# A change to a kernel

A Trainium2 kernel in raw Bass. Each change is traced through the code before it is run; then its result is given, and at the end why.

## The inputs

From the reference program:

~~~python
kernel_name = 'mk_flamingo_gated_d2_seqx_r4_4aa9a5'
~~~

The reference program's inputs, by name, type and shape:

~~~text
x: float32 [16, 256, 256]
ctx_768: float32 [16, 256, 192]
mask_BxS2_bk0: bool [16, 256]
g_xattn: float32 [2]
g_ffn: float32 [2]
L0_xattn_ln_x_g: float32 [192]
L0_xattn_ln_x_b: float32 [192]
L0_xattn_ln_l_g: float32 [256]
L0_xattn_ln_l_b: float32 [256]
L0_xattn_qn_g: float32 [64]
L0_xattn_kn_g: float32 [64]
L0_xattn_Wq: float32 [256, 256]
L0_xattn_Wkv: float32 [512, 192]
L0_xattn_Wlkv: float32 [512, 256]
L0_xattn_Wo: float32 [256, 256]
L0_xattn_bo: float32 [256]
L0_ffn_Wg: float32 [8, 256]
L0_ffn_W1: float32 [8, 352, 256]
L0_ffn_W2: float32 [8, 352, 256]
L0_ffn_W3: float32 [8, 256, 352]
L0_ffn_Ws1: float32 [352, 256]
L0_ffn_Ws2: float32 [352, 256]
L0_ffn_Ws3: float32 [256, 352]
L1_xattn_Wq: float32 [256, 256]
L1_xattn_bq: float32 [256]
L1_xattn_Wk: float32 [192, 256]
L1_xattn_bk: float32 [256]
L1_xattn_Wv: float32 [192, 256]
L1_xattn_bv: float32 [256]
L1_ffn_w_red: float32 [256, 16]
L1_ffn_wg: float32 [8, 16]
L1_ffn_W1: float32 [8, 256, 512]
L1_ffn_b1: float32 [8, 512]
L1_ffn_W2: float32 [8, 512, 256]
L1_ffn_b2: float32 [8, 256]
~~~

## The kernel

This version passes the check below. Parts that the changes do not touch are left out, as marked.

~~~python
import numpy as np
import concourse.bass as bass
from concourse import mybir
from contextlib import ExitStack
F32 = mybir.dt.float32
F16 = mybir.dt.float16
I32 = mybir.dt.int32
U32 = mybir.dt.uint32
U8 = mybir.dt.uint8
ALU = mybir.AluOpType
ACT = mybir.ActivationFunctionType
AX = mybir.AxisListType
ds = bass.ds
P = 128
B, S, C = 16, 256, 256
DC = 192
H, D = 4, 64
T = S // P
KC = C // P
NT = B * T
NTOK = B * S
E = 8
# ... lines 23 to 36 left out
class Chain:
    def __init__(self, eng, sem, base=0):
        self.eng, self.sem, self.base, self.n = eng, sem, base, 0
    def link(self, ins):
        self.n += 1
        ins.then_inc(self.sem, 1)
        self.eng.wait_ge(self.sem, self.base + self.n)
    def mark(self, ins):
        self.n += 1
        ins.then_inc(self.sem, 1)
    def wait(self):
        self.eng.wait_ge(self.sem, self.base + self.n)
# ... lines 49 to 56 left out
def program(nc, a, out):
    root = ExitStack()
    with root:
# ... lines 60 to 74 left out
        g["headsel"] = sb("head_select", [P, 2])
# ... lines 76 to 129 left out
def phase_constants(nc, a, g):
    with ExitStack() as c:
        sem = lambda n: phase_semaphore(nc, g, n)
        filled, chosen, gates_in, gates_done = sem("c_filled"), sem("c_chosen"), sem("c_gates_in"), sem("c_gates_done")
        graw = c.enter_context(nc.sbuf_tensor("gates_raw", [P, 4], F32))
        with nc.Block() as block:
# ... lines 136 to 144 left out
            def _(v):
# ... lines 146 to 149 left out
                v.memset(g["headsel"][:], 0.0).then_inc(filled, 1)
                v.wait_ge(filled, 1)
                v.memset(g["headsel"][0:D, 0:1], 1.0)
                v.memset(g["headsel"][D:P, 1:2], 1.0)
# ... lines 154 to 167 left out
def split_weights(nc, g, name, pieces):
    with ExitStack() as c:
        sem = lambda n: phase_semaphore(nc, g, n)
# ... lines 171 to 222 left out
def count(value):
    return max(value, 0) if isinstance(value, int) else value
def within(i, n):
    return not isinstance(i, int) or 0 <= i < n
def over_batches(eng, first, step, last=B - 3, peeled=4):
    for n in range(first, peeled):
        step(n, n % 2)
    end = peeled + (last + 1 - peeled) // 2 * 2
    with eng.Fori(peeled, end - 1, 2) as n:
        step(n, 0)
        step(n + 1, 1)
    for n in range(end, B + 1):
        step(n, n % 2)
class Route:
    def __init__(self, nc, g, c, tag, K, SL, PR, RUN, rows, wg):
        self.nc, self.g, self.K, self.SL, self.PR, self.RUN, self.rows, self.wg = nc, g, K, SL, PR, RUN, rows, wg
        sb = lambda n, s, d=F32: c.enter_context(nc.sbuf_tensor(f"{tag}_{n}", s, d))
        sem = lambda n: phase_semaphore(nc, g, f"{tag}_{n}")
        self.mv = sb("mean_var", [P, T, 2])
        self.st = sb("stats", [P, T, 6])
        self.rstd = sb("rstd", [P, T])
# ... lines 244 to 248 left out
        self.oh = [sb(f"onehot{k}", [P, T, E]) for k in range(K)]
# ... lines 250 to 254 left out
        self.slf = sb("slot_f", [P, T, K])
        self.idx = [sb(f"slot_idx{p}", [P, K, T], I32) for p in range(2)]
# ... lines 257 to 265 left out
        self.exp_ready = sem("exp_ready")
        self.assigned_ready = sem("assigned_ready")
        self.prefix_ready = sem("prefix_ready")
        self.idx_ready = sem("idx_ready")
        self.scattered = [sem(f"scattered{p}") for p in range(2)]
        self.stored = [sem(f"stored{p}") for p in range(2)]
        self.step = sem("route_step")
        self.pool_step = sem("route_pool_step")
        self.steps = 29 if K == 2 else 20
        self.zsteps = 6
    def pool_rstd(self, pool, n):
        ch = Chain(pool, self.pool_step, n * 2)
        pool.wait_ge(self.stats_ready, n + 1)
        ch.link(pool.tensor_tensor(self.rstd[:], self.mv[:, :, 1], self.g["epst"][:, 0:T], ALU.add))
        ch.mark(pool.tensor_tensor(self.rstd[:], self.rstd[:], self.g["mhalf"][:, 0:T], ALU.pow))
        ch.wait()
        pool.sem_inc(self.rstd_ready, 1)
    def vector_stats(self, v, n, x, ch):
        v.sem_inc(self.g["carried_v"], 1)
# ... lines 285 to 287 left out
        v.sem_inc(self.g["carried_v"], 1)
# ... lines 289 to 291 left out
    def vector_z(self, v, n, p, x, shared):
        v.wait_ge(self.rstd_ready, n + 1)
        v.wait_ge(self.scattered[p], count((n - p) * (8 * self.K * T)))
# ... lines 295 to 315 left out
    def pe_prefix(self, pe, n, bank):
        pe.wait_ge(self.assigned_ready, n + 1)
        g = self.g
        pe.matmul(bank[:, 0, :], g["triu"][:], self.A[:, 0, :], start=True, stop=True)
        pe.matmul(bank[:, 1, :], g["triu"][:], self.A[:, 1, :], start=True, stop=False)
        pe.matmul(bank[:, 1, :], g["ones"][:], self.A[:, 0, :], start=False, stop=True)
        pe.matmul(bank[:, 2, :], g["ones"][:], self.A[:, 0, :], start=True, stop=False)
        pe.matmul(bank[:, 2, :], g["ones"][:], self.A[:, 1, :], start=False, stop=True).then_inc(self.prefix_ready, 1)
# ... lines 324 to 326 left out
    def vector_choose(self, v, n, p, logits, ch):
# ... lines 328 to 331 left out
        for k in range(self.K):
# ... lines 333 to 337 left out
            if k == 0 and self.K == 2:
                ch.link(v.scalar_tensor_tensor(self.work[:], self.oh[0][:], -BIG, self.L[:], ALU.mult, ALU.add))
                src = self.work
        if self.K == 2:
            ch.link(v.tensor_tensor(self.A[:], self.oh[0][:], self.oh[1][:], ALU.add))
        else:
            ch.link(v.tensor_copy(self.A[:], self.oh[0][:]))
        v.sem_inc(self.assigned_ready, 1)
        ch.mark(v.tensor_tensor(self.d[:, :, 0:E], self.L[:], bc(self.m[0][:]), ALU.subtract))
        ch.mark(v.tensor_tensor(self.d[:, :, E], self.m[self.K - 1][:], self.m[0][:], ALU.subtract))
        ch.wait()
        v.sem_inc(self.shifted_ready, 1)
    def vector_slots(self, v, n, p, prefix, ch):
        v.wait_ge(self.exp_ready, n + 1)
        ch.link(v.tensor_reduce(self.sum[:], self.ex[:, :, 0:E], AX.X, ALU.add))
        ch.link(v.reciprocal(self.sum[:], self.sum[:]))
        ch.mark(v.tensor_copy(self.PR[:, ds(n * T, T), 0], self.sum[:]))
        if self.K == 2:
            ch.mark(v.tensor_tensor(self.PR[:, ds(n * T, T), 1], self.sum[:], self.ex[:, :, E], ALU.mult))
        v.wait_ge(self.prefix_ready, n + 1)
        ch.link(v.tensor_tensor(self.pos[:], prefix[:, 0:T, :], self.RUN[:].unsqueeze(1).to_broadcast([P, T, E]), ALU.add))
        ch.mark(v.tensor_tensor(self.RUN[:], self.RUN[:], prefix[:, T, :], ALU.add))
        for k in range(self.K):
            ch.link(v.tensor_tensor(self.eq[:], self.oh[k][:], self.pos[:], ALU.mult))
            ch.link(v.tensor_reduce(self.slf[:, :, k], self.eq[:], AX.X, ALU.add))
        ch.mark(v.tensor_copy(self.SL[:, ds(n * T, T), :], self.slf[:]))
        ch.link(v.tensor_copy(self.idx[p][:].rearrange("p k t -> p t k"), self.slf[:]))
        v.sem_inc(self.idx_ready, 1)
        assert ch.n == self.steps, ch.n
    def pool_scatter(self, pool, n, p):
        pool.wait_ge(self.idx_ready, n + 1)
        pool.sem_inc(self.g["carried"], 1)
        for k in range(self.K):
            for t in range(T):
                pool.indirect_dma_start(self.rows, bass.IndirectOffsetOnAxis(ap=self.idx[p][:, k, t:t + 1], axis=0),
                                        self.z[p][:, t, :], None).then_inc(self.scattered[p], 16)
    def finish(self, eng, shared):
        for p in range(2):
            eng.wait_ge(self.scattered[p], (B // 2) * self.K * T * 16)
            if shared:
                eng.wait_ge(self.stored[p], (B // 2) * 16)
def phase_attn0(nc, a, g):
    NS1 = DC - P
    with ExitStack() as c:
        sb = lambda n, s, d=F32: c.enter_context(nc.sbuf_tensor(f"a0_{n}", s, d))
        pb = lambda n: c.enter_context(nc.psum_tensor(f"a0_{n}", [P, 512], F32))
        sem = lambda n: phase_semaphore(nc, g, f"a0_{n}")
        wq, wo = sb("wq", [P, KC, C]), sb("wo", [P, KC, C])
        wl, wc = sb("wlkv", [P, KC, 2 * C]), sb("wkv", [P, 2, 2 * C])
# ... lines 387 to 390 left out
        gains, gmax, gneg = sb("gain_rows", [P, 2, D]), sb("gain_bound", [P, 1]), sb("gain_products", [P, D])
# ... lines 392 to 396 left out
        lT, cT = sb("lat_cols", [P, KC, S]), sb("ctx_cols", [P, 2, S])
        qs, sq = sb("q_tokens", [P, T * H, D]), sb("q_squares", [P, T * H, D])
        qn = sb("q_norm", [P, T, C])
        ksq = sb("k_squares", [P, 2, 512])
# ... lines 401 to 405 left out
        va = [sb(f"v_ones{p}", [P, 4, H, D + 1]) for p in range(2)]
        pm = [sb(f"probs{i}", [P, 4, S]) for i in range(2)]
        rs = sb("o_rsum", [P, T, H])
        on = sb("o_norm", [P, T, C])
        onT = sb("o_cols", [P, KC, S])
        xo = sb("x_mid", [P, T, C])
        RB = [pb("front0"), pb("front1")]
        TA, TB = pb("tail_cols"), pb("tail_rows")
        SC = [pb("scores0"), pb("scores1")]
        O = [pb("out0"), pb("out1")]
        rt = Route(nc, g, c, "r0", 2, g["SL0"], g["PR0"], g["RUN0"], g["z0"], wg)
# ... lines 417 to 419 left out
        proj_ready, freed_act, freed_dve = sem("proj_ready"), sem("proj_freed_act"), sem("proj_freed_dve")
        s1_ksq, s1_ssq, s1_ssk, s1_ss, s1_rq, s1_rr = (sem(f"s1_{x}") for x in ("ksq", "ssq", "ssk", "ss", "rq", "rr"))
        KSUM = TB[:, 256:256 + 16]
        s1_qn, s1_qturned, s1_qT = (sem(f"s1_{x}") for x in ("qn", "qturned", "qT"))
        scores, exps, pv = sem("scores"), sem("exps"), sem("pv")
        s2_on, s2_turned, s2_cols, s2_wo = (sem(f"s2_{x}") for x in ("on", "turned", "cols", "wo"))
# ... lines 426 to 428 left out
        loads = [(wq[:], a["wq0"].rearrange("(k p) f -> p k f", p=P)), (wo[:], a["wo0"].rearrange("(k p) f -> p k f", p=P)),
                 (wl[:], a["wlkv0"].rearrange("(k p) f -> p k f", p=P)),
# ... lines 431 to 433 left out
                 (gains[:, 0, :], a["qn"].rearrange("(o n) -> o n", o=1).to_broadcast([P, D])),
                 (gains[:, 1, :], a["kn"].rearrange("(o n) -> o n", o=1).to_broadcast([P, D])),
                 (masku[:], a["mask"])]
        small = [(lng[:, k:k + 1], a["ln_l_g"][k * P:(k + 1) * P]) for k in range(KC)] + \
# ... lines 438 to 440 left out
                [(gqk[h * D:(h + 1) * D, :], a["qn"]) for h in range(2)] + [(knraw[h * D:(h + 1) * D, :], a["kn"]) for h in range(2)]
        small = [(dst, src.rearrange("(p o) -> p o", o=1)) for dst, src in small]
        n_consts = 16 * (len(loads) + len(small))
        with nc.Block() as block:
            @block.sync
            def _(sp):
# ... lines 447 to 453 left out
                def store(m, p):
                    sp.wait_ge(rt.z_ready, m + 1)
                    sp.dma_start(g["z0"][ds(m * S + SHARED, S), :].rearrange("(t p) c -> p t c", p=P), rt.z[p][:]).then_inc(rt.stored[p], 16)
                def step(n, q):
                    if within(n + 3, B):
                        load(n + 3, 1 - q)
                    if within(n - 1, B):
                        store(n - 1, 1 - q)
                over_batches(sp, -3, step, B - 4)
                rt.finish(sp, True)
            @block.gpsimd
            def _(pool):
                def rstd(m):
                    ch = Chain(pool, p1, m * P1)
# ... lines 468 to 475 left out
                    pool.sem_inc(s1_rstd, 1)
                    assert ch.n == P1, ch.n
                def squares(m, p):
                    pool.wait_ge(s1_ssk, count(m))
                    for i in range(2):
                        pool.wait_ge(freed_act, 3 * m + 2 + i)
                        ins = pool.tensor_tensor(ksq[:, i, :], kT[p][:, i, :], kT[p][:, i, :], ALU.mult)
                    ins.then_inc(s1_ksq, 1)
# ... lines 484 to 491 left out
                def step(n, q):
                    if within(n + 2, B):
                        rstd(n + 2)
                    if within(n - 1, B):
                        rt.pool_rstd(pool, n - 1)
                    if within(n + 1, B):
                        squares(n + 1, 1 - q)
                        q_scales(n + 1)
                        k_scales(n + 1, 1 - q)
                    if within(n - 1, B):
                        rt.pool_scatter(pool, n - 1, 1 - q)
                over_batches(pool, -2, step)
            @block.scalar
            def _(act):
                act.wait_ge(consts_ready, 1)
                def front_cols(m):
                    act.wait_ge(proj_ready, count(5 * m))
                    act.wait_ge(s1_turned, 2 * m + 1)
                    for k in range(KC):
                        ins = act.activation(lT[:, k, :], RB[0][:, k * S:(k + 1) * S], ACT.Identity, bias=lnb[:, k:k + 1], scale=lng[:, k:k + 1])
                    ins.then_inc(s1_cols, 1)
                    act.wait_ge(s1_turned, 2 * m + 2)
                    for k, (o, w) in enumerate(CTX_CHUNKS):
                        ins = act.activation(cT[0:w, k, :], RB[1][0:w, k * S:(k + 1) * S], ACT.Identity, bias=cnb[0:w, k:k + 1], scale=cng[0:w, k:k + 1])
                    ins.then_inc(s1_cols, 1)
                def front_qk(m, p):
                    act.wait_ge(s1_qn, count(m))
                    act.wait_ge(proj_ready, 5 * m + 1)
                    act.activation(qs[:].rearrange("p h d -> p (h d)"), RB[0][:], ACT.Copy).then_inc(freed_act, 1)
                    act.wait_ge(scores, count(8 * (m - 1)))
                    for i in range(2):
                        act.wait_ge(proj_ready, 5 * m + 2 + i)
                        act.activation(kT[p][:, i, :], RB[1 - i][:], ACT.Copy).then_inc(freed_act, 1)
                def front_q(m, p):
                    act.wait_ge(s1_qturned, m + 1)
                    act.activation(qT[p][:].rearrange("p k s -> p (k s)"), RB[1][:], ACT.Copy, scale=gqk[:, 0:1]).then_inc(s1_qT, 1)
                def head(m, p, h):
                    for jp in range(2):
                        if jp == 0:
                            act.wait_ge(pv, count(4 * m + h - 1) if h else count(4 * m))
                        act.wait_ge(scores, 8 * m + 2 * h + jp + 1)
                        if h == 0 and jp == 0:
                            act.wait_ge(s1_rr, m + 1)
                        for j in range(2):
                            jt = jp + 2 * (1 - j)
                            b = maskf[:, ds(m, 1), jt] if jt < 2 else bias[:, 0:1]
                            act.activation(pm[h % 2][:, jt, :], SC[jp][:, j * S:(j + 1) * S], ACT.Exp, bias=b,
                                           scale=rr[p][:, jt * 4 + h:jt * 4 + h + 1]).then_inc(exps, 1)
# ... lines 540 to 543 left out
                def step(n, q):
                    core, front, tail = within(n, B), within(n + 1, B), within(n - 1, B)
                    if core:
                        head(n, q, 0)
                    if tail:
                        tail_cols(n - 1)
                    if front:
                        front_cols(n + 1)
                    if core:
                        head(n, q, 1)
                    if front:
                        front_qk(n + 1, 1 - q)
                    if core:
                        head(n, q, 2)
                    if tail:
                        rt.act_cols(act, n - 1, TA[:].rearrange("p (k s) -> p k s", k=KC))
                    if core:
                        head(n, q, 3)
                    if front:
                        front_q(n + 1, 1 - q)
                    if tail:
                        rt.act_exp(act, n - 1)
                over_batches(act, -1, step)
            @block.vector
            def _(v):
                v.wait_ge(consts_in, n_consts)
                ch = Chain(v, const_step)
                ch.link(v.scalar_tensor_tensor(gqk[:], gqk[:], D ** -0.5, knraw[:], ALU.mult, ALU.mult))
                ch.link(v.tensor_tensor(gneg[:], gains[:, 0, :], gains[:, 1, :], ALU.mult))
                ch.link(v.tensor_reduce(gmax[:], gneg[:], AX.X, ALU.max, apply_absolute_value=True))
                ch.link(v.tensor_scalar(bias[:], gmax[:], -(D ** 0.5), None, ALU.mult))
# ... lines 575 to 578 left out
                for p in range(2):
                    ch.mark(v.memset(va[p][:], 1.0))
                ch.wait()
                v.sem_inc(consts_ready, 3)
                chains = {}
                def pre_stats(m, p):
                    ch = chains["front"] = Chain(v, d0, m * D0)
# ... lines 586 to 591 left out
                    v.sem_inc(g["carried_v"], 1)
# ... lines 593 to 602 left out
                    ins.then_inc(s1_norm, 1)
                def front_squares(m, p):
                    ch = chains["front1"] = Chain(v, d1, m * D1)
                    v.wait_ge(freed_act, 3 * m + 1)
                    ch.link(v.tensor_tensor(sq[:], qs[:], qs[:], ALU.mult))
                    v.wait_ge(s1_rq, count(m))
                    ch.link(v.tensor_reduce(ss[:, 0:8], sq[:], AX.X, ALU.add))
                    ch.mark(v.tensor_scalar(ss[:, 0:8], ss[:, 0:8], 1.0 / D, 1e-16, ALU.mult, ALU.max))
                    ch.wait()
                    v.sem_inc(s1_ssq, 1)
                def front_v(m, p):
                    v.wait_ge(pv, count(4 * (m - 1)))
                    for i in range(2):
                        v.wait_ge(proj_ready, 5 * m + 4 + i)
                        v.tensor_copy(va[p][:, 2 * i:2 * i + 2, :, 0:D].rearrange("p j h d -> p (j h) d"),
                                      RB[1 - i][:].rearrange("p (x d) -> p x d", d=D)).then_inc(freed_dve, 1)
                def front_sums(m):
                    ch = chains["front1"]
                    v.wait_ge(s1_rr, count(m))
                    v.wait_ge(s1_ssk, m + 1)
                    ch.link(v.tensor_scalar(ss[:, 8:24], KSUM, 1.0 / D, 1e-16, ALU.mult, ALU.max))
                    v.sem_inc(s1_ss, 1)
                    assert ch.n == D1, ch.n
                def front_qn(m):
                    v.wait_ge(s1_qturned, count(m))
                    v.wait_ge(s1_rq, m + 1)
                    v.tensor_tensor(qn[:].rearrange("p t (h d) -> p (t h) d", d=D), qs[:], rq[:].unsqueeze(2).to_broadcast([P, 8, D]),
                                    ALU.mult).then_inc(s1_qn, 1)
                def tail_on(m):
                    ch = chains["tail"] = Chain(v, d2, m * D2)
                    v.wait_ge(pv, 4 * m + 4)
                    ov = [O[t][:, 0:H * (D + 1)].rearrange("p (h e) -> p h e", h=H) for t in range(T)]
                    for t in range(T):
                        ch.mark(v.reciprocal(rs[:, t, :], ov[t][:, :, D]))
                    ch.wait()
                    v.wait_ge(s2_turned, count(m))
                    for t in range(T):
                        ins = v.tensor_tensor(on[:, t, :].rearrange("p (h d) -> p h d", h=H), ov[t][:, :, 0:D],
                                              rs[:, t, :].unsqueeze(2).to_broadcast([P, H, D]), ALU.mult)
                    ins.then_inc(s2_on, 1)
                def tail_x1(m):
                    ch = chains["tail"]
                    xr = g["XR"][:, ds(m * T, T), :]
                    v.wait_ge(s2_wo, m + 1)
                    ch.link(v.scalar_tensor_tensor(xo[:], TB[:].rearrange("p (t c) -> p t c", t=T), g["gate"][:, 0:1], xr, ALU.mult, ALU.add))
                    ch.link(v.tensor_tensor(xr, xo[:], bo[:].unsqueeze(1).to_broadcast([P, T, C]), ALU.add))
                    assert ch.n == D2, ch.n
                    chains["route"] = Chain(v, rt.step, m * rt.steps)
                    rt.vector_stats(v, m, XRTile(g["XR"], m), chains["route"])
                def step(n, q):
                    front, tail = within(n + 1, B), within(n - 1, B)
                    m = n - 1
                    if tail:
                        tail_on(m)
                    if within(n + 2, B):
                        pre_stats(n + 2, q)
                    if tail:
                        tail_x1(m)
                    if within(n + 2, B):
                        pre_norm(n + 2, q)
                    if tail:
                        rt.vector_z(v, m, 1 - q, XRTile(g["XR"], m), True)
                    if front:
                        front_squares(n + 1, 1 - q)
                        front_v(n + 1, 1 - q)
                        front_qn(n + 1)
                        front_sums(n + 1)
                    if tail:
                        rt.vector_choose(v, m, 1 - q, TB[:, 0:T * E].rearrange("p (t e) -> p t e", t=T), chains["route"])
                    if tail:
                        rt.vector_slots(v, m, 1 - q, TB[:, 128:128 + (T + 1) * E].rearrange("p (t e) -> p t e", t=T + 1), chains["route"])
                over_batches(v, -2, step)
            @block.tensor
            def _(pe):
                pe.wait_ge(consts_ready, 2)
                ident = g["ident"]
                def turn(m):
                    pe.wait_ge(s1_norm, m + 1)
                    pe.wait_ge(freed_dve, count(2 * m))
                    for k in range(KC):
                        for t in range(T):
                            ins = pe.transpose(RB[0][:, k * S + t * P:k * S + (t + 1) * P], xn[:, t, k * P:(k + 1) * P], ident[:])
                    ins.then_inc(s1_turned, 1)
                    pe.wait_ge(s1_qT, count(m))
                    for t in range(T):
                        for k, (o, w) in enumerate(CTX_CHUNKS):
                            ins = pe.transpose(RB[1][0:w, k * S + t * P:k * S + (t + 1) * P], cn[:, t, o:o + w], ident[:])
                    ins.then_inc(s1_turned, 1)
                def project_qk(m):
                    pe.wait_ge(s1_cols, 2 * m + 1)
                    for t in range(T):
                        for k in range(KC):
                            ins = pe.matmul(RB[0][:, t * C:(t + 1) * C], lT[:, k, t * P:(t + 1) * P], wq[:, k, :], start=k == 0, stop=k == KC - 1)
                    ins.then_inc(proj_ready, 1)
                    pe.wait_ge(s1_cols, 2 * m + 2)
                    for i in range(2):
                        bank = RB[1 - i]
# ... lines 700 to 703 left out
                        for k in range(KC):
                            ins = pe.matmul(bank[:, S:2 * S], wl[:, k, i * P:(i + 1) * P], lT[:, k, :], start=k == 0, stop=k == KC - 1)
                        ins.then_inc(proj_ready, 1)
                def project_v_ctx(m):
                    pe.wait_ge(freed_act, 3 * m + 2)
                    for t in range(T):
# ... lines 710 to 727 stand in the diff
                    for i in range(2):
                        for t in range(T):
                            ins = pe.transpose(RB[1][:, i * S + t * P:i * S + (t + 1) * P], qn[:, t, i * P:(i + 1) * P], ident[:])
                    ins.then_inc(s1_qturned, 1)
                def score(m, p, h):
                    lo = (h % 2) * D
                    for jp in range(2):
# ... lines 735 to 739 left out
                        for j in range(2):
                            jt = jp + 2 * (1 - j)
                            ins = pe.matmul(SC[jp][:, j * S:(j + 1) * S], kT[p][lo:lo + D, h // 2, jt * P:(jt + 1) * P],
                                            qT[p][lo:lo + D, h // 2, :], start=True, stop=True)
                        ins.then_inc(scores, 1)
                def products(m, p, h):
                    if h == 0:
                        pe.wait_ge(freed_dve, 2 * m + 2)
                        pe.wait_ge(s2_on, count(m))
                    pe.wait_ge(exps, 16 * m + 4 * h + 4)
                    for t in range(T):
                        for jt in range(4):
                            ins = pe.matmul(O[t][:, h * (D + 1):(h + 1) * (D + 1)], pm[h % 2][:, jt, t * P:(t + 1) * P], va[p][:, jt, h, :],
                                            start=jt == 0, stop=jt == 3)
                    ins.then_inc(pv, 1)
                def turn_o(m):
                    pe.wait_ge(rt.cols_ready, count(m))
# ... lines 757 to 761 left out
                def project_o(m):
                    pe.wait_ge(rt.idx_ready, count(m))
                    pe.wait_ge(s2_cols, m + 1)
                    for t in range(T):
                        for k in range(KC):
                            ins = pe.matmul(TB[:, t * C:(t + 1) * C], onT[:, k, t * P:(t + 1) * P], wo[:, k, :], start=k == 0, stop=k == KC - 1)
                    ins.then_inc(s2_wo, 1)
                def step(n, q):
                    core, front, tail = within(n, B), within(n + 1, B), within(n - 1, B)
                    m, f, fq = n - 1, n + 1, 1 - q
                    if core:
                        score(n, q, 0)
                    if tail:
                        turn_o(m)
                    if front:
                        turn(f)
                    if core:
                        score(n, q, 1)
                        products(n, q, 0)
                    if tail:
                        project_o(m)
                    if front:
                        project_qk(f)
                    if core:
                        score(n, q, 2)
                        products(n, q, 1)
                    if tail:
                        rt.pe_turn(pe, m, 1 - q, TA[:].rearrange("p (k s) -> p k s", k=KC))
                    if core:
# ... lines 791 to 804 stand in the diff
                    if tail:
                        rt.pe_prefix(pe, m, TB[:, 128:128 + (T + 1) * E].rearrange("p (t e) -> p t e", t=T + 1))
                over_batches(pe, -1, step)
class XRTile:
    def __init__(self, xr, n):
        self.xr, self.n = xr, n
    def __getitem__(self, k):
        _, t, _ = k
        return self.xr[:, ds(self.n * T + t, 1), :].rearrange("p o c -> p (o c)")
def phase_table(nc, a, g, layer):
    RUN, routed, dummy, zd = ((g["RUN0"], ROUTED0, DUMMY0, g["z0"]), (g["RUN1"], ROUTED1, DUMMY1, g["z1"]))[layer]
    tiles = TILES0 if layer == 0 else ROUTED1
    E1 = E + 1
    with ExitStack() as c:
        sb = lambda n, s, d=F32: c.enter_context(nc.sbuf_tensor(f"t{layer}_{n}", s, d))
        sem = lambda n: phase_semaphore(nc, g, f"t{layer}_{n}")
# ... lines 821 to 823 left out
        cnt, more = sb("count", [P, E]), sb("more", [P, E, NT])
        nt, before, upto, base = sb("tiles_of", [P, E]), sb("tiles_before", [P, E1]), sb("tiles_upto", [P, E1]), sb("base", [P, E1])
        ge, lt = sb("after_first", [P, routed, E1]), sb("before_last", [P, routed, E1])
        row, ex, runi = sb("row", [P, tiles]), sb("ex", [P, tiles]), sb("run_int", [P, E], I32)
        iotas, step, run_ready, padded = sem("iotas"), sem("step"), sem("run_ready"), sem("padded")
        K = 2 - layer
        SL = g[f"SL{layer}"][:].rearrange("p n k -> p (n k)")
        slf, sel, less, dbase = sb("slots", [P, NT * K]), sb("slot_after", [P, NT * K, E]), sb("slot_less", [P, NT * K]), sb("base_steps", [P, E])
        with nc.Block() as block:
# ... lines 833 to 838 left out
            def _(v):
                ch = Chain(v, step)
                tt = v.tensor_tensor
                ch.link(v.tensor_copy(runi[:], RUN[:]))
                v.sem_inc(run_ready, 1)
# ... lines 844 to 878 left out
                full = [P, NT * K, E]
# ... lines 880 to 892 left out
def over_tiles(eng, step, n):
    for s in range(-3, 8):
        step(s, s % 4)
    end = 8 + (n - 3 - 8) // 4 * 4
    with eng.Fori(8, end - 3, 4) as s:
        for q in range(4):
            step(s + q, q)
    for s in range(end, n + 3):
        step(s, s % 4)
def phase_experts(nc, a, g, layer):
    if layer == 0:
        tiles, F, zd, yd, EW = TILES0, F0, g["z0"], g["y0"], E + 1
        wh, wl, uh, ul, NF = g["w13h"], g["w13l"], g["w2h"], g["w2l"], 2
        chunks = F0_CHUNKS
    else:
        tiles, F, zd, yd, EW = ROUTED1, F1, g["z1"], g["y1"], E
        wh, wl, uh, ul, NF = g["v1h"], g["v1l"], g["v2h"], g["v2l"], 1
# ... lines 910 to 913 left out
    with ExitStack() as c:
        sb = lambda n, s, d=F32: c.enter_context(nc.sbuf_tensor(f"e{layer}_{n}", s, d))
        pb = lambda n: c.enter_context(nc.psum_tensor(f"e{layer}_{n}", [P, 512], F32))
        sem = lambda n: phase_semaphore(nc, g, f"e{layer}_{n}")
# ... lines 918 to 934 left out
        with nc.Block() as block:
            @block.sync
            def _(sp):
                def step(s, q):
                    i, p = s + 3, (q + 3) % NZ
                    if within(i, tiles):
# ... lines 941 to 944 left out
                    if within(i, tiles):
# ... lines 946 to 951 left out
            def _(pe):
                pe.wait_ge(blank, 1)
                def step(s, q):
                    i, p = s + 1, (q + 1) % 2
                    if within(i, tiles):
# ... lines 957 to 963 left out
                    if within(i, tiles):
# ... lines 965 to 967 left out
                        for k in range(KC):
                            for x, w in ((xh, wh), (xh, wl), (xl, wh)):
# ... lines 970 to 975 left out
                    if within(i, tiles):
# ... lines 977 to 985 left out
                    if within(i, tiles):
# ... lines 987 to 993 left out
            def _(act):
                def step(s, q):
                    i, p = s + 1, (q + 1) % 2
                    if within(i, tiles):
# ... lines 998 to 1001 left out
                    if within(i, tiles):
# ... lines 1003 to 1011 left out
                    if within(i, tiles) and layer == 0:
# ... lines 1013 to 1016 left out
                    if within(i, tiles):
# ... lines 1018 to 1022 left out
            def _(v):
                v.memset(HT[:], 0.0).then_inc(blank, 1)
                def step(s, q):
                    i, p = s + 1, (q + 1) % 2
                    if within(i, tiles):
# ... lines 1028 to 1031 left out
                    if within(i, tiles):
# ... lines 1033 to 1042 left out
                    if within(i, tiles) and layer == 1:
# ... lines 1044 to 1048 left out
                    if within(i, tiles):
# ... lines 1050 to 1055 left out
def phase_attn1(nc, a, g):
    with ExitStack() as c:
        sb = lambda n, s, d=F32: c.enter_context(nc.sbuf_tensor(f"a1_{n}", s, d))
        pb = lambda n: c.enter_context(nc.psum_tensor(f"a1_{n}", [P, 512], F32))
        sem = lambda n: phase_semaphore(nc, g, f"a1_{n}")
# ... lines 1061 to 1071 left out
        lT, cT = sb("x_cols", [P, KC, S]), sb("ctx_cols", [P, 2, S])
# ... lines 1073 to 1079 left out
        SC, PT, O, R = pb("scores"), pb("prob_turn"), pb("out"), pb("route")
        rt = Route(nc, g, c, "r1", 1, g["SL1"], g["PR1"], g["RUN1"], g["z1"], wg)
# ... lines 1082 to 1085 left out
        proj_ready, freed_act, freed_dve = sem("proj_ready"), sem("proj_freed_act"), sem("proj_freed_dve")
        scored, maxed, expd, p_turned, p_cols, pv = (sem(x) for x in ("scored", "maxed", "expd", "p_turned", "p_cols", "pv"))
# ... lines 1088 to 1096 left out
        with nc.Block() as block:
            @block.sync
            def _(sp):
# ... lines 1100 to 1107 left out
                def step(n, q):
                    if within(n + 4, B):
                        load_y(n + 4, q)
                    if within(n + 3, B):
                        load_ctx(n + 3, 1 - q)
                over_batches(sp, -4, step, B - 5)
                rt.finish(sp, False)
            @block.gpsimd
            def _(pool):
                pool.wait_ge(wg_norms, 1)
                pool.tensor_tensor(wnorm[:], wnorm[:], g["mhalf"][0:E, 0:1], ALU.pow).then_inc(wg_norms, 1)
                def fetch(n, p):
                    pool.wait_ge(slots_ready, n + 1)
                    pool.sem_inc(g["carried"], 1)
# ... lines 1122 to 1124 left out
                def rstd(m):
                    ch = Chain(pool, p1, m * P1)
# ... lines 1127 to 1129 left out
                    pool.sem_inc(s1_rstd, 1)
                    assert ch.n == P1
                def step(n, q):
                    if within(n - 1, B):
                        rt.pool_rstd(pool, n - 1)
                    if within(n + 2, B):
                        rstd(n + 2)
                    if within(n + 4, B):
                        fetch(n + 4, q)
                    if within(n - 1, B):
                        rt.pool_scatter(pool, n - 1, 1 - q)
                over_batches(pool, -4, step, B - 5)
            @block.scalar
            def _(act):
                act.wait_ge(consts_ready, 1)
                def columns(m):
                    act.wait_ge(proj_ready, count(3 * m))
                    act.wait_ge(s1_turned, m + 1)
                    act.activation(lT[:].rearrange("p k s -> p (k s)"), BT[:], ACT.Copy)
                    for k, (o, w) in enumerate(CTX_CHUNKS):
                        ins = act.activation(cT[0:w, k, :], BC[0:w, k * S:(k + 1) * S], ACT.Copy)
                    ins.then_inc(s1_cols, 1)
                def bias_qk(m, p):
                    act.wait_ge(scored, count(m - 1))
                    for i, (dst, b) in enumerate(((qT, bq), (kT, bk))):
                        act.wait_ge(proj_ready, 3 * m + 1 + i)
# ... lines 1156 to 1164 left out
                def prob_columns(n):
                    act.wait_ge(pv, count(n))
                    act.wait_ge(p_turned, n + 1)
                    act.activation(pT[:].rearrange("p j s -> p (j s)"), PT[:], ACT.Copy).then_inc(p_cols, 1)
                def step(n, q):
                    core, front, tail = within(n, B), within(n + 1, B), within(n - 1, B)
                    if front:
                        columns(n + 1)
                    if core:
                        exps(n)
                    if tail:
                        rt.act_cols(act, n - 1, O[:].rearrange("p (k s) -> p k s", k=KC))
                    if core:
                        prob_columns(n)
                    if front:
                        bias_qk(n + 1, 1 - q)
                    if tail:
                        rt.act_exp(act, n - 1)
                over_batches(act, -1, step)
            @block.vector
            def _(v):
                v.wait_ge(consts_in, n_consts)
                ch = Chain(v, cstep)
# ... lines 1188 to 1190 left out
                v.sem_inc(wg_norms, 1)
                v.wait_ge(wg_norms, 2)
                ch.link(v.tensor_scalar(wg1[:], wg1[:], wnorm[:, 0:1], None, ALU.mult))
                v.sem_inc(consts_ready, 1)
                v.wait_ge(wg_turned, 1)
                ch.link(v.tensor_copy(wgn[:], R[0:16, 0:E]))
                v.sem_inc(consts_ready, 1)
                v.wait_ge(wg_turned, 2)
                ch.link(v.tensor_copy(wg[:].rearrange("p k e -> p (k e)"), R[:, 16:16 + KC * E]))
                v.sem_inc(consts_ready, 1)
                chains = {}
# ... lines 1202 to 1205 left out
                def pre_x2(m, p):
                    ch = Chain(v, d1, m * D1)
# ... lines 1208 to 1215 left out
                    v.sem_inc(s1_x2, 1)
# ... lines 1217 to 1220 left out
                    v.sem_inc(g["carried_v"], 1)
# ... lines 1222 to 1224 left out
                    assert ch.n == D1, ch.n
# ... lines 1226 to 1232 left out
                def bias_v(m, p):
                    v.wait_ge(pv, count(m - 1))
                    v.wait_ge(proj_ready, 3 * m + 3)
                    v.tensor_tensor(vt[p][:], PJ[0][:].rearrange("p (t c) -> p t c", t=T), bv[:].unsqueeze(1).to_broadcast([P, T, C]), ALU.add).then_inc(freed_dve, 1)
# ... lines 1237 to 1240 left out
                def tail_x3(m):
                    ch = Chain(v, d2, m * D2)
# ... lines 1243 to 1245 left out
                    v.wait_ge(pv, m + 1)
                    xr = XRTile(g["XR"], m)
                    for t in range(T):
                        ch.mark(v.scalar_tensor_tensor(xr[:, t, :], O[:, t * C:(t + 1) * C], rs[:, t:t + 1], xr[:, t, :], ALU.mult, ALU.add))
                    ch.wait()
                    assert ch.n == D2, ch.n
                    chains["route"] = Chain(v, rt.step, m * rt.steps)
                    rt.vector_stats(v, m, xr, chains["route"])
                def step(n, q):
                    core, front, tail = within(n, B), within(n + 1, B), within(n - 1, B)
                    m = n - 1
                    if tail:
                        tail_x3(m)
                    if core:
                        maxima(n)
                    if within(n + 2, B):
                        pre_x2(n + 2, q)
                    if tail:
                        rt.vector_z(v, m, 1 - q, XRTile(g["XR"], m), False)
                    if within(n + 4, B):
                        slots(n + 4, q)
                    if within(n + 2, B):
                        pre_norm(n + 2)
                    if front:
                        bias_v(n + 1, 1 - q)
                    if tail:
                        rt.vector_choose(v, m, 1 - q, R[:, 0:T * E].rearrange("p (t e) -> p t e", t=T), chains["route"])
                        rt.vector_slots(v, m, 1 - q, R[:, 128:128 + (T + 1) * E].rearrange("p (t e) -> p t e", t=T + 1), chains["route"])
                over_batches(v, -4, step, B - 5)
            @block.tensor
            def _(pe):
                ident = g["ident"]
                pe.wait_ge(consts_ready, 1)
                pe.transpose(R[0:16, 0:E], wg1[:], ident[0:E, 0:E]).then_inc(wg_turned, 1)
                pe.wait_ge(consts_ready, 2)
                for k in range(KC):
                    ins = pe.matmul(R[:, 16 + k * E:16 + (k + 1) * E], w_red[:, k * P:(k + 1) * P], wgn[:], start=True, stop=True)
# ... lines 1283 to 1295 left out
                def project_qk(m):
                    pe.wait_ge(s1_cols, m + 1)
                    pe.wait_ge(freed_dve, count(m))
                    for i in range(KC):
                        for k in range(KC):
                            ins = pe.matmul(PJ[0][:, i * S:(i + 1) * S], wq[:, k, i * P:(i + 1) * P], lT[:, k, :], start=k == 0, stop=k == KC - 1)
                    ins.then_inc(proj_ready, 1)
# ... lines 1303 to 1306 left out
                    ins.then_inc(proj_ready, 1)
                def project_v(m):
# ... lines 1309 to 1312 left out
                    ins.then_inc(proj_ready, 1)
# ... lines 1314 to 1327 left out
                def products(n, p):
                    pe.wait_ge(rt.cols_ready, count(n))
                    pe.wait_ge(freed_dve, n + 1)
                    pe.wait_ge(p_cols, n + 1)
                    for t in range(T):
                        for j in range(T):
                            ins = pe.matmul(O[:, t * C:(t + 1) * C], pT[:, j, t * P:(t + 1) * P], vt[p][:, j, :], start=j == 0, stop=j == T - 1)
                    ins.then_inc(pv, 1)
                def step(n, q):
                    core, front, tail = within(n, B), within(n + 1, B), within(n - 1, B)
                    m = n - 1
                    if front:
                        turn(n + 1, 1 - q)
                    if core:
                        score(n, q)
                    if front:
                        project_qk(n + 1)
                    if tail:
                        rt.pe_turn(pe, m, 1 - q, O[:].rearrange("p (k s) -> p k s", k=KC))
                    if core:
                        turn_probs(n)
                    if front:
                        project_v(n + 1)
                    if tail:
                        pe.wait_ge(rt.idx_ready, count(m))
                        rt.pe_logits(pe, m, R[:, 0:T * E].rearrange("p (t e) -> p t e", t=T))
                    if core:
                        products(n, q)
                    if tail:
                        rt.pe_prefix(pe, m, R[:, 128:128 + (T + 1) * E].rearrange("p (t e) -> p t e", t=T + 1))
                over_batches(pe, -1, step)
def phase_out(nc, a, g, out):
    with ExitStack() as c:
        sb = lambda n, s, d=F32: c.enter_context(nc.sbuf_tensor(f"o_{n}", s, d))
        sem = lambda n: phase_semaphore(nc, g, f"o_{n}")
        NB = 4
        prs = sb("scaled_probs", [P, NT])
        idx = [sb(f"slots{p}", [P, 1, T], I32) for p in range(NB)]
        y = [sb(f"y{p}", [P, T, C]) for p in range(NB)]
# ... lines 1367 to 1370 left out
        with nc.Block() as block:
# ... lines 1372 to 1398 left out
            def _(pool):
                with pool.Fori(0, B - NB + 1, NB) as n:
                    for p in range(NB):
                        pool.wait_ge(slots_ready, n + p + 1)
                        pool.sem_inc(g["carried"], 1)
# ... lines 1404 to 1452 left out
~~~

## The check

Each version is built for the chip and then run in the instruction-level simulator with its race detector on. The run must end, and the outputs must be finite and agree with the reference within bounds. A version can fail by a data race, a semaphore race, a deadlock, NaN or inf, wrong values, a read of memory that it has not written, or a refusal by the build. The simulator fills memory that was never written with NaN and refuses most reads of bytes that still belong to an earlier tile.

## Change 1, to the kernel above

~~~diff
--- before.py
+++ after.py
@@ -710,18 +710,18 @@
                         for k, (o, w) in enumerate(CTX_CHUNKS):
                             ins = pe.matmul(RB[1][:, t * C:(t + 1) * C], cT[0:w, k, t * P:(t + 1) * P], wc[0:w, k, C:2 * C], start=k == 0, stop=k == 1)
                     ins.then_inc(proj_ready, 1)
-                def project_v_lat(m):
+                def project_v_lat_key_sums(m):
                     pe.wait_ge(freed_act, 3 * m + 3)
                     for t in range(T):
                         for k in range(KC):
-                            ins = pe.matmul(RB[0][:, t * C:(t + 1) * C], lT[:, k, t * P:(t + 1) * P], wl[:, k, C:2 * C], start=k == 0, stop=k == KC - 1)
-                    ins.then_inc(proj_ready, 1)
-                def key_sums(m):
-                    pe.wait_ge(s1_ksq, m + 1)
-                    for jt in range(4):
-                        for i in range(2):
-                            ins = pe.matmul(KSUM[:, jt * 4 + i * 2:jt * 4 + i * 2 + 2], ksq[:, i, jt * P:(jt + 1) * P], g["headsel"][:], start=True, stop=True)
+                            pe.matmul(RB[0][:, t * C:(t + 1) * C], lT[:, k, t * P:(t + 1) * P], wl[:, k, C:2 * C], start=k == 0, stop=k == KC - 1)
+                            if t == 0 and k == 0:
+                                pe.wait_ge(s1_ksq, m + 1)
+                            jt = t * KC + k
+                            for i in range(2):
+                                ins = pe.matmul(KSUM[:, jt * 4 + i * 2:jt * 4 + i * 2 + 2], ksq[:, i, jt * P:(jt + 1) * P], g["headsel"][:], start=True, stop=True)
                     ins.then_inc(s1_ssk, 1)
+                    pe.sem_inc(proj_ready, 1)
                 def turn_q(m):
                     pe.wait_ge(freed_dve, 2 * m + 1)
                     pe.wait_ge(s1_qn, m + 1)
@@ -791,14 +791,12 @@
                         score(n, q, 3)
                     if front:
                         project_v_ctx(f)
+                    if core:
+                        products(n, q, 2)
                     if tail:
                         rt.pe_logits(pe, m, TB[:, 0:T * E].rearrange("p (t e) -> p t e", t=T))
                     if front:
-                        key_sums(f)
-                    if core:
-                        products(n, q, 2)
-                    if front:
-                        project_v_lat(f)
+                        project_v_lat_key_sums(f)
                         turn_q(f)
                     if core:
                         products(n, q, 3)
~~~

### Trace

1. Hunks.
- Hunk 1 merges `project_v_lat` and `key_sums`. V matmuls write RB[0] (bank front0) and key sums write KSUM = `TB[:, 256:272]` (bank tail_rows). The wait on `s1_ksq` now stands after the first V matmul. `s1_ssk` is raised by the last KSUM matmul. `proj_ready` no longer rides on a matmul; it is raised by `pe.sem_inc(proj_ready, 1)`.
- Hunk 2 moves `products(n, q, 2)` ahead of `rt.pe_logits`, and calls the merged function after the logits.

2. Indices of the merged loop. T = 2 and KC = 2, so (t,k) = (0,0),(0,1),(1,0),(1,1) gives jt = 0,1,2,3. With i = 0,1, the KSUM columns are 0:2, 2:4, then 4:8, 8:12 and 12:16. That is the same 16 columns as the removed loop. `ksq[:, i, jt * P:(jt + 1) * P]` reaches 512 at jt = 3, which is in shape. The stationary operand is 128 columns and the moving one is `headsel` [P, 2], as in the removed lines. Every operand is legal.

3. Does interleaving break an accumulation? The V group for t = 0 starts in RB[0] at k = 0. Two KSUM matmuls with `start=True` follow, and then k = 1 accumulates. The Trainium skill's PSUM page says a first matmul clears bits only over the bank that holds its output. KSUM lies in TB and V in RB[0], so the RB[0] bits survive. In TB the logits group at columns 0:16 is already complete when KSUM clears bits, and clearing touches no data. Each KSUM matmul stands alone. The arithmetic is right.

4. Do PE and VectorE collide in TB? Logits are written before KSUM, and `vector_choose` runs after `front_sums`, which waits `s1_ssk >= m + 1`. That increment rides on the last KSUM matmul, and MATMULs complete in program order. `pe_prefix` waits `assigned_ready`. `project_o` waits `idx_ready`. The TB accesses stay ordered.

5. Does moving `products(n, q, 2)` close a cycle? Take n = 4, f = 5. It needs `exps >= 16*4 + 12 = 76`, which is head 2 of batch 4. ScalarE reaches that head after `front_qk(5, ...)`. `front_qk` needs `proj_ready` 26, 27 and 28; `project_qk(5)` raises these before this point on PE. Head 2 needs `pv >= 4*4 + 1 = 17` (products 0) and scores up to 8*4+6 = 38, both issued earlier. Head 2 needs neither logits nor key sums. `act_cols` follows head 2 and uses `pe_turn`, also issued earlier. `head(3)` waits `pv >= 18` from products 1. No cycle arises.

6. Can the V rows now wait for ever on `s1_ksq`? `squares(5)` waits `s1_ssk >= 5`, raised in the previous step, and `freed_act` 17 and 18 from `front_qk(5)`. Before it, the pool runs `rstd(6)` and `pool_rstd(3)`. Their inputs come from `pre_stats` and `vector_stats`, which VectorE issues before `front_v(5)`. The bodies of `rstd` and `vector_stats` are partly left out, but neither names anything past `front_v` in the printed lines. At the start, n = -1, f = 0, there is no tail or core, `squares(0)` waits `s1_ssk >= 0`, and `freed_act` goes to 3. At n = 14, f = 15, the same chain holds; for n = 15 and 16 the merged function is not called. No deadlock.

7. What does `proj_ready` say now? The removed form was `ins.then_inc(proj_ready, 1)` on the last V matmul. The new sequence at m = 0 is: V(0,0), wait ksq >= 1, KSUM twice, V(0,1), KSUM twice, V(1,0), KSUM twice, V(1,1), KSUM twice with `s1_ssk` on the last, then `pe.sem_inc(proj_ready, 1)`. No PE wait on `s1_ssk` stands between the last matmuls and that increment. The Trainium skill's PSUM page states that a semaphore operation is a sequencer instruction. It says the sequencer waits only until prior instructions are dispatched, so the increment can fire while a matmul is in flight. TensorE's queue is 64 deep, so twelve matmuls can all sit in it.

8. Who relies on that increment? `front_v(m)` with i = 1 runs `v.wait_ge(proj_ready, 5 * m + 5)`, then a `tensor_copy` out of `RB[0]` into `va[p][:, 2:4]`. For m = 0 the fifth increment is the `sem_inc`. Does another wait on VectorE cover V(1,1)? `front_squares` waits `freed_act >= 1`, which concerns the Q projection. `front_sums` waits `s1_ssk`, which would cover it, but stands after `front_v` and `front_qn`. So nothing orders the write of `RB[0][:, 256:512]` by V(1,1) before VectorE's read of the same bank. The same gap exists for every m up to 15.

9. Do other sem_inc uses show the same shape? `v.sem_inc(s1_ssq, 1)` comes after `ch.wait()`, and `idx_ready` comes after `ch.link`, which waits. Those increments follow observed completion; the new one does not.

10. Is there also a semaphore hazard? `project_v_ctx(m)` raises the fourth increment at matmul completion. Several PE waits follow it (`exps`, `freed_act >= 3m+3`, `s1_ksq`), and none of the printed ones observes that completion. In principle the sequencer's increment could arrive first and meet `5 * m + 4`. In practice the v_ctx matmuls lie well ahead of it, with at least 12 matmuls and a ksq wait between. This is the weaker overtaking; the waits inside `pe_logits` are left out and cannot be judged.

11. Next consumers. `turn(m+1)` waits `freed_dve`, raised by the same copies, so overwriting RB[0] is guarded. `turn_q` writes RB[1] after `freed_dve >= 2m+1`, which the i = 0 copy raises. Both hold.

12. Weighing. Arithmetic, bank bits and waiting order survive. The fault is the detached completion increment: PE's last latent-V write and VectorE's copy of RB[0] have nothing ordering them, a PSUM bank conflict included, already at the first front batch. A semaphore complaint on `proj_ready` is possible but secondary. The forecast is a data race on RB[0].

Verdict before the run: it fails with a data race (chance of passing: 14 in 100).

### Result

The version failed with a semaphore race.

~~~text
SemaphoreRace: PE (I-2787) increments semaphore 130:a0_proj_ready from 4 to 5 and is not ordered after DVE (I-1561)'s wait for it >= 4, which can be met by PE (I-2772) (incremented it to 4) and also by this update: on hardware the wait may pass after either.
~~~

## Trying a fix

Step 10 found it: PE I-2787 is `pe.sem_inc(proj_ready, 1)`, 4 to 5; I-2772 is the context-V matmul's increment to 4, which DVE I-1561 awaits in `front_v(0)`. The increment must ride the last V matmul, which also closes step 7's gap.

~~~diff
--- before.py
+++ after.py
@@ -715,5 +715,7 @@
                     for t in range(T):
                         for k in range(KC):
-                            pe.matmul(RB[0][:, t * C:(t + 1) * C], lT[:, k, t * P:(t + 1) * P], wl[:, k, C:2 * C], start=k == 0, stop=k == KC - 1)
+                            ins = pe.matmul(RB[0][:, t * C:(t + 1) * C], lT[:, k, t * P:(t + 1) * P], wl[:, k, C:2 * C], start=k == 0, stop=k == KC - 1)
+                            if t == T - 1 and k == KC - 1:
+                                ins.then_inc(proj_ready, 1)
                             if t == 0 and k == 0:
                                 pe.wait_ge(s1_ksq, m + 1)
@@ -722,5 +724,4 @@
                                 ins = pe.matmul(KSUM[:, jt * 4 + i * 2:jt * 4 + i * 2 + 2], ksq[:, i, jt * P:(jt + 1) * P], g["headsel"][:], start=True, stop=True)
                     ins.then_inc(s1_ssk, 1)
-                    pe.sem_inc(proj_ready, 1)
                 def turn_q(m):
                     pe.wait_ge(freed_dve, 2 * m + 1)
~~~

The fifth increment now completes with the matmul at t = 1, k = 1, after the fourth on the same in-order engine, and the copy of RB[0] waits for it. The count stays five per batch, and `s1_ssk` keeps its own matmul. The two KSUM matmuls that follow write TB, not RB[0], and `front_sums` waits for them. The remaining risk is an ordering in the left-out lines that the moved products or the interleaving disturbs; it looks small. Chance of passing: 90 in 100.

The patched version passed the check.

The run confirms that carrying the fifth increment on the V matmul at t = 1, k = 1 removes the race; a chip did not run it. This cures the fault and gives up nothing of the merged loop or the moved products. "The increment must ride the last V matmul" is too strong: a `sem_inc` after a PE wait for `s1_ssk >= m + 1` would also be ordered.

## Why change 1 failed

The deciding rule is that an increment which a wait did not count is safe when it is ordered after that wait, or after the increments that the wait counted. The standalone update had neither: no PE wait observed DVE's wait or the completion of the context-V matmuls. Before the change both increments rode on matmuls, which the Trainium skill's TensorE page says complete in program order.

By the PSUM page's rule a chip is exposed too: VectorE could read RB[1] or RB[0] early, or collide in the bank (not run).

The trace in hindsight. Step 10 went wrong. It found the very race: "the sequencer's increment could arrive first and meet `5 * m + 4`". It then dropped it with "In practice the v_ctx matmuls lie well ahead of it". Distance is no ordering. Step 7 had already said that twelve matmuls fit in a 64-deep queue. At m = 0 the `s1_ksq` wait needs only `freed_act` 2 and 3, so it observes nothing of v_ctx.

Step 12 therefore ranked the semaphore race second. The message names the wait for 4 and the increment that can meet it too early, not a read of RB[0].

Steps 7 and 8 name the right line. Their unordered read of RB[0] is a second consequence of it, which the run did not report. The counts 76, 38, 17 and 18, and the twelve matmuls, hold.

To carry over. When an increment moves from a TensorE matmul to a standalone `sem_inc` on a semaphore that earlier matmuls also raise, check every lower threshold waited on as well as the new one; queue distance does not order the increments.
